# A change to a kernel

A Trainium2 kernel in raw Bass. Each change is traced through the code before it is run; then its result is given, and at the end why.

## The inputs

The reference program's inputs, by name, type and shape:

~~~text
x: float32 [32, 100, 256]
ctx_1024: float32 [32, 361, 256]
mask_BxS2_bk0: bool [32, 361]
L0_attn_WQ: float32 [16, 256, 64]
L0_attn_WK: float32 [16, 256, 64]
L0_attn_WV_down: float32 [16, 256, 64]
L0_attn_WV_up: float32 [16, 64, 256]
L0_xattn_q_w: float32 [256, 256]
L0_xattn_q_b: float32 [256]
L0_xattn_kv_w: float32 [256, 512]
L0_xattn_kv_b: float32 [512]
L0_xattn_proj_w: float32 [256, 256]
L0_xattn_proj_b: float32 [256]
L0_ffn_router_w: float32 [8, 256]
L0_ffn_gate_w: float32 [8, 704, 256]
L0_ffn_up_w: float32 [8, 704, 256]
L0_ffn_down_w: float32 [8, 256, 704]
~~~

## The kernel

This version passes the check below. Parts that the changes do not touch are left out, as marked.

~~~python
from contextlib import ExitStack
from math import prod
import concourse.bass as bass
from concourse import mybir
F32 = mybir.dt.float32
F32R = mybir.dt.float32r
U8 = mybir.dt.uint8
U32 = mybir.dt.uint32
I32 = mybir.dt.int32
ALU = mybir.AluOpType
ACT = mybir.ActivationFunctionType
AX_X = mybir.AxisListType.X
B, S, E = 32, 100, 256
KE = E // 128
# ... lines 15 to 17 left out
GB = 4
# ... lines 19 to 24 left out
PR = 96
MASK_ROW, MAX_ROW = 96, 97
CTX = [(0, 121), (121, 120), (241, 120)]
TILES = [(p, S * h0 + w * i, w) for p, (h0, n) in enumerate(PARTS)
         for w in [S * n // (4 if n == 5 else 5)] for i in range(S * n // w)]
RUNS = [(0, 0, 500), (1, 500, 500), (2, 1000, 300), (2, 1300, 300)]
# ... lines 31 to 37 left out
def wait(eng, sem, value):
    if isinstance(value, int) and value <= 0:
        return
    eng.wait_ge(sem, value)
def self_attention(nc, io, mem):
    take, take_more = mem["gate_up"], mem["down"]
    raw = lambda t: t.bitcast(F32)
    with ExitStack() as ctx:
        sb = lambda name, shape, dt=F32: ctx.enter_context(nc.sbuf_tensor(name, shape, dt))
        sem = lambda name: ctx.enter_context(nc.semaphore(name))
        bank = [ctx.enter_context(nc.psum_tensor(f"a_bank{i}", [128, 512], F32)) for i in range(8)]
# ... lines 49 to 52 left out
        ident = sb("a_ident", [128, 128])
        below = sb("a_below", [S, S])
        w = [take(128, KE, N1 * D1) for _ in range(3)]
        w_hi, w_lo = ([sb(f"a_{n}_{half}", [128, KE, N1 * D1], F32R) for n in ("wq", "wk", "wv")] for half in ("hi", "lo"))
        wu = take(128, C1, E)
        x_raw = take(128, KE, GS)
        x_hi, x_lo = (sb(f"a_x_{half}", [128, 2, KE, GS], F32R) for half in ("hi", "lo"))
# ... lines 60 to 63 left out
        neg_max = sb("a_neg_max", [S, 2, 2, GB])
# ... lines 65 to 85 left out
        q_ready, k_ready, q_evac, k_evac = (sem(n) for n in ("a_q_ready", "a_k_ready", "a_q_evac", "a_k_evac"))
# ... lines 87 to 111 left out
        def _(sp):
# ... lines 113 to 119 left out
            sp.dma_start(ident[:, :], io["ident"]).then_inc(consts_in, 16)
# ... lines 121 to 139 left out
        def _(pe):
            def project(i, ps, c, u):
                cols = slice(128 * c, 128 * c + 128)
                for j, (half, x) in enumerate(((w_hi[i], x_hi), (w_lo[i], x_hi), (w_hi[i], x_lo))):
                    for k in range(KE):
                        last = pe.matmul(ps[:, 0:GS], half[:, k, cols], x[:, u, k, :],
                                         start=(j == k == 0), stop=(j == 2 and k == KE - 1))
                return last
            def project_qk(g, c, n, u):
                if c == 0:
                    pe.wait_ge(x_split, g + 1)
                for i, ps, ready, evac in ((0, q_ps, q_ready, q_evac), (1, k_ps, k_ready, k_evac)):
# ... lines 152 to 155 left out
            def score(g, c, n, u):
                pe.wait_ge(q_evac, n + 1)
# ... lines 158 to 165 left out
            def values(g, c, n, u):
                pe.wait_ge(share_ready, n + 1)
                wait(pe, shareT_evac, n)
                for b in range(GB):
                    last = pe.transpose(share_ps[:, S * b:S * b + S], share[:, c % 2, b, :], ident[0:S, 0:S])
# ... lines 171 to 189 left out
        def _(act):
            def evacuate(g, c, n, u):
                act.wait_ge(q_ready, n + 1)
                wait(act, scores_ready, 2 * n - 2)
                for h in range(2):
                    rows = slice(64 * h, 64 * h + 64)
                    last = act.activation(q_blk[rows, c % 2, :, h, :], q_ps[rows, 0:GS].rearrange("p (b s) -> p b s", b=GB),
                                          ACT.Copy, scale=D1 ** -0.5)
                last.then_inc(q_evac, 1)
                act.wait_ge(k_ready, n + 1)
                act.activation(kT[:, c % 2, :], k_ps[:, 0:GS], ACT.Copy).then_inc(k_evac, 1)
            def exps(g, c, n, u):
                wait(act, diag_ready, n - 1)
                wait(act, share_ready, n - 1)
                for i in range(2):
                    act.wait_ge(max_ready, 2 * n + 1 + i)
                    for b in range(GB):
                        last = act.activation(probs[:, c % 2, i, b, :], scores[:, c % 2, i, b, :], ACT.Exp,
                                              bias=neg_max[:, c % 2, i, b:b + 1],
                                              accum_out=total[:, c % 2, i, b:b + 1])
                last.then_inc(exp_done, 1)
            def share_copy(g, c, n, u):
                act.wait_ge(shareT_ready, n + 1)
                wait(act, v_scaled, n - 1)
                act.activation(shareT[:, c % 2, :], share_ps[:, 0:GS], ACT.Copy, scale=1.0 / N1).then_inc(shareT_evac, 1)
            def tokens_hi(g, u):
                act.wait_ge(xT_in, 16 * g + 16)
                wait(act, v_ready, C1 * (g - 1))
                act.activation(x_hi[:, u], x_raw, ACT.Copy).then_inc(x_hi_made, 1)
# ... lines 219 to 222 left out
            for i in range(3):
                act.wait_ge(w_in[i], 16)
                act.activation(w_hi[i][:, :, :], w[i], ACT.Copy).then_inc(w_hi_made, 1)
# ... lines 226 to 228 left out
        def _(pool):
            def pick(g, c, n, u):
                pool.wait_ge(exp_done, n + 1)
                wait(pool, sums_ready, n - 1)
                eye = ident[0:S, 0:S].unsqueeze(1).to_broadcast([S, 2 * GB, S])
# ... lines 234 to 245 left out
        def _(dve):
            def mask(g, c, n, u):
# ... lines 248 to 259 left out
                for i in range(2):
                    dve.wait_ge(masked, 2 * n + 1 + i)
                    dve.tensor_reduce(neg_max[:, c % 2, i], scores[:, c % 2, i], AX_X, ALU.max,
# ... lines 263 to 308 left out
            def tokens_lo(g, u):
                dve.wait_ge(x_hi_made, g + 1)
                wait(dve, v_ready, C1 * (g - 1))
                dve.tensor_tensor(x_lo[:, u], x_raw, raw(x_hi[:, u]), ALU.subtract).then_inc(x_split, 1)
# ... lines 313 to 316 left out
            for i in range(3):
                dve.wait_ge(w_hi_made, i + 1)
                dve.tensor_tensor(w_lo[i][:, :, :], w[i], raw(w_hi[i][:, :, :]), ALU.subtract).then_inc(w_split, 1)
            dve.wait_ge(consts_in, 32)
            run(dve, [(7, add_up), (5, scale_values), (1, mask), (3, shares), (7, statistics), (8, normalize), (0, next_tokens_lo)])
def cross_attention(nc, io, mem):
    wq, wp, oh = mem["q_w"], mem["p_w"], mem["choice"]
    with ExitStack() as ctx:
        SC = S2 + S2 % 2
        raw = lambda t: t.bitcast(F32)
        sb = lambda name, shape, dt=F32: ctx.enter_context(nc.sbuf_tensor(name, shape, dt))
        sem = lambda name: ctx.enter_context(nc.semaphore(name))
        bank = [ctx.enter_context(nc.psum_tensor(f"b_bank{i}", [128, 512], F32)) for i in range(8)]
        front_ps, stream_ps, exp_ps, o_ps, misc_ps = bank[0], bank[1:4], bank[4:6], bank[6], bank[7]
        ident = sb("b_ident", [128, 128])
        q_bias, k_bias = sb("b_q_bias", [PR, 3]), sb("b_k_bias", [PR, 3])
        v_bias = mem["v_bias"]
        wk_hi, wk_lo = (sb(f"b_wk_{n}", [128, KE, 3 * PR], F32R) for n in ("hi", "lo"))
        wv_hi, wv_lo = (sb(f"b_wv_{n}", [128, KE, E], F32R) for n in ("hi", "lo"))
        block_of = sb("b_block_of", [PR, N2])
        sum_of = sb("b_sum_of", [128, 128])
        rank = sb("b_rank", [S, X])
        router = sb("b_router", [128, KE, X])
        mask_u8 = sb("b_mask_u8", [B, S2], U8)
        mask_f = mem["probs"][0:B, 0, 0:SC]
        x1_nat, x1_res = mem["x1_nat"], mem["x1_res"][:, 0, :]
        c_T = mem["c_T"]
        c_hi, c_lo = (sb(f"b_c_{n}", [128, 2, KE, SC], F32R) for n in ("hi", "lo"))
        x1_T = mem["x1_T"]
        q_T = mem["q_T"]
        qT_hi, qT_lo = (sb(f"b_qT_{n}", [PR, 3, S], F32R) for n in ("hi", "lo"))
        q_hi, q_lo = (sb(f"b_q_{n}", [PR + 2, 2, N2 * S], F32R) for n in ("hi", "lo"))
        k_hi, k_lo = (sb(f"b_k_{n}", [PR + 2, 2, 3, SC], F32R) for n in ("hi", "lo"))
        v = mem["v"].rearrange("c a (i h d) -> c a i h d", i=3, h=N2)
        neg_max = sb("b_neg_max", [125, len(TILES)])
        max_hi, max_lo = (sb(f"b_max_{n}", [8, 2, 125], F32R) for n in ("hi", "lo"))
        probs = mem["probs"]
        o_raw, inv, o_T = (mem[n][:, 0, :] for n in ("o_raw", "inv", "o_T"))
        y = sb("b_y", [S, 2, E])
        pause = sb("b_pause", [1, 1])
        stats, mv = sb("b_stats", [S, 6]), sb("b_mv", [S, 2, 2])
        veps, rstd, half = sb("b_veps", [S, 1]), sb("b_rstd", [S, 1]), sb("b_half", [S, 1])
        x2_T = mem["x2_T"]
        best, value, first = sb("b_best", [S, 1]), sb("b_value", [S, X]), sb("b_first", [S, 1])
        zeros = mem["zeros"][:, 0, :]
        zeros_out = sem("b_zeros_out")
        consts_in, mask_read, mask_made, mask_out, ones_set = (sem(n) for n in (
            "b_consts_in", "b_mask_read", "b_mask_made", "b_mask_out", "b_ones_set"))
        x1_in, mask_in, max_in = ([sem(f"b_{n}{p}") for p in range(2)] for n in ("x1_in", "mask_in", "max_in"))
        ctx_in = sem("b_ctx_in")
        res_in, x2_out = sem("b_res_in"), [sem(f"b_x2_out{p}") for p in range(2)]
        x1T_ready, x1T_evac, q_ready, q_evac, q_split, blk_ready = (sem(n) for n in (
            "b_x1T_ready", "b_x1T_evac", "b_q_ready", "b_q_evac", "b_q_split", "b_blk_ready"))
        w_hi_made, w_split, c_hi_made, c_split, k_hi_made, max_hi_made = (sem(n) for n in (
            "b_w_hi_made", "b_w_split", "b_c_hi_made", "b_c_split", "b_k_hi_made", "b_max_hi_made"))
        k_ready, k_evac, v_ready, v_evac, score_ready, max_done = (sem(n) for n in (
            "b_k_ready", "b_k_evac", "b_v_ready", "b_v_evac", "b_score_ready", "b_max_done"))
        maxT_ready, maxT_evac, shifted_ready, exp_done = (sem(n) for n in (
            "b_maxT_ready", "b_maxT_evac", "b_shifted_ready", "b_exp_done"))
        o_ready, o_evac, sums_ready, inv_ready, o_normed, y_ready = (sem(n) for n in (
            "b_o_ready", "b_o_evac", "b_sums_ready", "b_inv_ready", "b_o_normed", "b_y_ready"))
        added, stats_done, var_ready, rstd_ready, x2_ready = (sem(n) for n in (
            "b_added", "b_stats_done", "b_var_ready", "b_rstd_ready", "b_x2_ready"))
        x2T_ready, x2T_evac, logits_ready, picked = (sem(n) for n in (
            "b_x2T_ready", "b_x2T_evac", "b_logits_ready", "b_picked"))
        def run(eng, position):
            for b in range(4):
                position(b, b % 2)
            with eng.Fori(2, B // 2 - 1) as pair:
                for p in range(2):
                    position(2 * pair + p, p)
            for b in range(B - 2, B + 2):
                position(b, b % 2)
        def live(b):
# ... lines 391 to 396 stand in the diff
                (zeros[:, E:E + 1], float(B * S)))
        passes = lambda hi_a, lo_a, hi_b, lo_b: ((hi_a, hi_b), (lo_a, hi_b), (hi_a, lo_b))
        block = ctx.enter_context(nc.Block())
        @block.sync
        def _(sp):
            for dst, src in ((ident[:, :], io["ident"]), (q_bias[:, :], io["q_b"]), (k_bias[:, :], io["k_b"]),
                             (v_bias[0:CTX[0][1], 0, :], io["v_b"].partition_broadcast(CTX[0][1])), (block_of[:, :], io["block_of"]),
                             (sum_of[:, :], io["sum_of"]), (rank[:, :], io["rank"]), (router[:, :, :], io["router"]),
                             (mem["k_w"], io["k_w"]), (mem["v_w"], io["v_w"]), (wq, io["q_w"]), (wp, io["p_w"])):
                sp.dma_start(dst, src).then_inc(consts_in, 16)
            sp.dma_start(mask_u8[:, :], io["mask"]).then_inc(mask_read, 16)
            sp.wait_ge(mask_made, 2)
            sp.dma_start(io["mask_f"], mask_f[:, :]).then_inc(mask_out, 16)
            sp.wait_ge(mask_out, 16)
            sp.wait_ge(ones_set, len(ROWS))
            def load(b, p):
                if not live(b):
                    return
                wait(sp, x1T_ready, b - 1)
                sp.dma_start(x1_nat[:, p, :], io["x1"][bass.ds(b * S, S), :]).then_inc(x1_in[p], 16)
                wait(sp, shifted_ready, 12 * (b - 1))
                for part in range(3):
                    sp.dma_start(raw(k_hi[MASK_ROW:MASK_ROW + 1, p, part, :]), io["mask_f"][bass.ds(b, 1), :]).then_inc(mask_in[p], 16)
            def load_context(b):
                if live(b):
                    wait(sp, c_split, b)
                    sp.dma_start(c_T, io["ctxT"][bass.ds(b, 1)].rearrange("a p k s -> (a p) k s")).then_inc(ctx_in, 16)
            def fetch(b):
                sp.dma_start(mem["gate_up"][:, bass.ds(b * FF, 2 * FF)], io["gate_up"][bass.ds(b * 64, 128), :])\
                  .then_inc(mem["gate_up_in"], 16)
            def position(b, p):
                if live(b) and p == 0 and not (isinstance(b, int) and b == 2 * (X * KE - 1)):
                    fetch(b)
                if live(b - 1):
                    wait(sp, added, b - 1)
                    sp.dma_start(x1_res[:, :], io["x1"][bass.ds((b - 1) * S, S), :]).then_inc(res_in, 16)
                if live(b - 2):
# ... lines 434 to 436 left out
                if live(b):
                    for i, (q, m) in enumerate(((q_hi, max_hi), (q_lo, max_lo))):
                        sp.wait_ge((max_hi_made, maxT_evac)[i], 2 * b + 2)
                        sp.dma_start(raw(q[MAX_ROW:MAX_ROW + 1, p, 0:1000]).rearrange("o (t w) -> o t w", t=8),
                                     raw(m[0:8, 0, 0:125])).then_inc(max_in[p], 16)
                        sp.dma_start(raw(q[MAX_ROW:MAX_ROW + 1, p, 1000:1600]).rearrange("o (t w) -> o t w", t=5),
                                     raw(m[0:5, 1, 0:120])).then_inc(max_in[p], 16)
                load_context(b + 2)
            load(0, 0)
            load_context(0)
            load_context(1)
            sp.dma_start(io["sorted"].rearrange("(p r) e -> p r e", p=128),
                         zeros[:, :].unsqueeze(1).to_broadcast([128, NT * SLOTS // 128, E + 1])).then_inc(zeros_out, 16)
            run(sp, position)
            sp.wait_ge(zeros_out, 16)
            for p in range(2):
                sp.wait_ge(x2_out[p], 16 * (B // 2))
        @block.gpsimd
        def _(pool):
            for n, (rows, value) in enumerate(ROWS):
                pool.memset(rows, value).then_inc(ones_set, 1)
                pool.wait_ge(ones_set, n + 1)
            pool.wait_ge(consts_in, 16 * 12)
            def position(b, p):
                if live(b):
                    wait(pool, shifted_ready, 12 * (b - 1))
                for i, (blk, q) in enumerate(((q_hi, qT_hi), (q_lo, qT_lo))):
                    if live(b):
                        pool.wait_ge(q_split, 2 * b + i + 1)
                        for part, (h0, n) in enumerate(PARTS):
                            cols = blk[0:PR, p, S * h0:S * (h0 + n)].rearrange("r (h s) -> r h s", h=n)
                            pool.tensor_tensor(cols, raw(q[:, part, :]).unsqueeze(1).to_broadcast([PR, n, S]),
                                               block_of[:, h0:h0 + n].unsqueeze(2).to_broadcast([PR, n, S]),
                                               ALU.mult).then_inc(blk_ready, 1)
                    if i == 0 and live(b - 2):
                        pool.wait_ge(var_ready, b - 1)
                        pool.tensor_tensor(rstd[:, :], veps[:, :], half[:, :], ALU.pow).then_inc(rstd_ready, 1)
            run(pool, position)
        @block.tensor
        def _(pe):
            pe.wait_ge(consts_in, 16 * 12)
            pe.wait_ge(ones_set, len(ROWS))
            pe.wait_ge(w_split, 2)
            def turn_x1(b, p):
                pe.wait_ge(x1_in[p], 8 * slot(b, p))
                wait(pe, q_evac, b)
# ... lines 483 to 498 stand in the diff
                                         x1_T[:, k, :], start=(k == 0), stop=(k == KE - 1))
                last.then_inc(q_ready, 1)
            def values(b, p):
                for i, (c0, n) in enumerate(CTX):
                    pe.wait_ge(k_evac, 3 * b + i + 1)
                    for j, (c, w) in enumerate(passes(c_hi, c_lo, wv_hi, wv_lo)):
                        for k in range(KE):
                            last = pe.matmul(stream_ps[i][0:n, 0:E], c[:, p, k, c0:c0 + n], w[:, k, :],
                                             start=(j == k == 0), stop=(j == 2 and k == KE - 1))
                    last.then_inc(v_ready, 1)
            def rows(b, p, t):
                part, col, w = TILES[t]
                if t == 0:
                    pe.wait_ge(k_evac, 3 * b + 3)
                    pe.wait_ge(mask_in[p], 24 * slot(b, p))
                pe.wait_ge(blk_ready, 6 * b + part + 1)
                if t < 3:
                    pe.wait_ge(v_evac, 3 * b + t + 1)
                else:
                    pe.wait_ge(max_done, 13 * b + t - 2)
                pe.matmul(stream_ps[t % 3][0:w, 0:SC], q_hi[0:MASK_ROW + 1, p, col:col + w],
# ... lines 520 to 528 stand in the diff
                if r == j == 0:
                    pe.wait_ge(max_in[p], 32 * slot(b, p))
                    pe.wait_ge(blk_ready, 6 * b + 6)
                e = 3 * r + j
                wait(pe, exp_done, 12 * b + e - 1)
                for i, (k, q) in enumerate(passes(k_hi, k_lo, q_hi, q_lo)):
                    last = pe.matmul(exp_ps[e % 2][0:n, 0:w], k[0:MAX_ROW + 1, p, part, c0:c0 + n],
                                     q[0:MAX_ROW + 1, p, col:col + w], start=(i == 0), stop=(i == 2))
                last.then_inc(shifted_ready, 1)
            def attend(b, p, quad):
# ... lines 539 to 545 stand in the diff
                        last = pe.matmul(o_ps[32 * q:32 * q + 32, S * quad:S * quad + S], v[0:n, p, j, h, :],
                                         probs[0:n, j, S * h:S * h + S], start=(j == 0), stop=(j == 2),
                                         tile_position=(0, 32 * q))
                if quad == 3:
                    last.then_inc(o_ready, 1)
            def sums(b):
                pe.wait_ge(o_evac, b + 1)
                wait(pe, picked, 4 * (b - 1) + 2)
                pe.matmul(misc_ps[:, 0:4 * S], sum_of[:, :], o_raw, start=True, stop=True).then_inc(sums_ready, 1)
            def project(b):
                pe.wait_ge(o_normed, b + 1)
                for quad in range(4):
                    last = pe.matmul(misc_ps[0:S, 0:E], o_T[:, S * quad:S * quad + S], wp[:, quad, :],
                                     start=(quad == 0), stop=(quad == 3))
                last.then_inc(y_ready, 1)
            def turn(b, p):
                pe.wait_ge(x2_ready, b + 1)
                for k in range(KE):
                    last = pe.transpose(misc_ps[:, S * k:S * k + S], y[:, p, 128 * k:128 * k + 128], ident[0:S, 0:S])
                last.then_inc(x2T_ready, 1)
            def route(b):
                pe.wait_ge(x2T_evac, b + 1)
                for k in range(KE):
                    last = pe.matmul(misc_ps[0:S, 0:X], x2_T[:, k, :], router[:, k, :], start=(k == 0), stop=(k == KE - 1))
                last.then_inc(logits_ready, 1)
# ... lines 571 to 577 stand in the diff
                    values(b, p)
                for r in range(4):
                    for j in range(3):
                        if then:
                            shifted(b - 1, 1 - p, r, j)
                        if now and 3 * r + j >= 1:
                            rows(b, p, 3 * r + j - 1)
                    if then and r >= 1:
                        attend(b - 1, 1 - p, r - 1)
                    if old and r == 1:
                        turn(b - 2, p)
                    if old and r == 2:
                        route(b - 2)
                if now:
                    rows(b, p, 11)
                    rows(b, p, 12)
                if then:
                    attend(b - 1, 1 - p, 3)
                if live(b + 1):
# ... lines 597 to 604 stand in the diff
        def _(act):
            def exps(b, r):
                part, col, w = RUNS[r]
                for j, (c0, n) in enumerate(CTX):
                    e = 3 * r + j
                    act.wait_ge(shifted_ready, 12 * b + e + 1)
                    act.activation(probs[0:n, j, col:col + w], exp_ps[e % 2][0:n, 0:w], ACT.Exp).then_inc(exp_done, 1)
            def position(b, p):
                now, then, old = live(b), live(b - 1), live(b - 2)
                if now:
                    wait(act, shifted_ready, 12 * (b - 1))
                    for part in range(3):
                        act.wait_ge(k_ready, 3 * b + part + 1)
                        act.activation(k_hi[0:PR, p, part, :], stream_ps[part][0:PR, 0:SC], ACT.Identity,
                                       bias=k_bias[:, part:part + 1]).then_inc(k_hi_made, 1)
                if then:
                    wait(act, o_ready, b - 1)
                    exps(b - 1, 0)
                    exps(b - 1, 1)
                context_hi(b + 1, 1 - p)
                if old:
                    act.wait_ge(x2T_ready, b - 1)
                    wait(act, logits_ready, b - 2)
                    act.activation(x2_T[:, :, :], misc_ps[:, 0:KE * S].rearrange("p (k s) -> p k s", k=KE),
                                   ACT.Copy).then_inc(x2T_evac, 1)
                if then:
                    exps(b - 1, 2)
                    exps(b - 1, 3)
                    act.wait_ge(o_ready, b)
                    wait(act, o_normed, b - 1)
                    act.activation(o_raw, o_ps[:, 0:4 * S], ACT.Copy).then_inc(o_evac, 1)
                if now:
# ... lines 637 to 644 stand in the diff
                    act.wait_ge(x1T_ready, b + 1)
                    wait(act, q_ready, b)
                    act.activation(x1_T[:, :, :], front_ps[:, 0:KE * S].rearrange("p (k s) -> p k s", k=KE),
                                   ACT.Copy).then_inc(x1T_evac, 1)
            def context_hi(b, p):
                if live(b):
                    act.wait_ge(ctx_in, 16 * b + 16)
                    wait(act, v_ready, 3 * (b - 1))
                    act.activation(c_hi[:, p], c_T, ACT.Copy).then_inc(c_hi_made, 1)
            act.wait_ge(consts_in, 16 * 12)
            act.activation(wk_hi[:, :, :], mem["k_w"], ACT.Copy).then_inc(w_hi_made, 1)
            act.activation(wv_hi[:, :, :], mem["v_w"], ACT.Copy).then_inc(w_hi_made, 1)
            context_hi(0, 0)
            x1_turned(0)
            run(act, position)
        @block.vector
        def _(dve):
            dve.wait_ge(mask_read, 16)
            dve.memset(mask_f[:, S2:SC], MASKED).then_inc(mask_made, 1)
            dve.tensor_scalar(mask_f[:, 0:S2], mask_u8[:, :], MASKED, None, ALU.mult).then_inc(mask_made, 1)
            dve.wait_ge(consts_in, 16 * 12)
            dve.wait_ge(ones_set, len(ROWS))
            for i, (lo, hi, w) in enumerate(((wk_lo, wk_hi, mem["k_w"]), (wv_lo, wv_hi, mem["v_w"]))):
                dve.wait_ge(w_hi_made, i + 1)
                dve.tensor_tensor(lo[:, :, :], w, raw(hi[:, :, :]), ALU.subtract).then_inc(w_split, 1)
            def context_lo(b, p):
                if live(b):
                    dve.wait_ge(c_hi_made, b + 1)
                    wait(dve, v_ready, 3 * (b - 1))
                    dve.tensor_tensor(c_lo[:, p], c_T, raw(c_hi[:, p]), ALU.subtract).then_inc(c_split, 1)
            def keys_lo(b, p):
                wait(dve, shifted_ready, 12 * (b - 1))
                for part in range(3):
                    dve.wait_ge(k_hi_made, 3 * b + part + 1)
                    dve.scalar_tensor_tensor(out=k_lo[0:PR, p, part, :], in0=stream_ps[part][0:PR, 0:SC],
                                             scalar=k_bias[:, part:part + 1], in1=raw(k_hi[0:PR, p, part, :]),
                                             op0=ALU.add, op1=ALU.subtract).then_inc(k_evac, 1)
            def queries(b):
                dve.wait_ge(q_ready, b + 1)
                wait(dve, q_split, 2 * b)
                dve.tensor_tensor(q_T, front_ps[0:PR, 2 * S:5 * S].rearrange("r (t s) -> r t s", t=3),
                                  q_bias[:, :].unsqueeze(2).to_broadcast([PR, 3, S]), ALU.add).then_inc(q_evac, 1)
                dve.wait_ge(q_evac, b + 1)
                wait(dve, blk_ready, 6 * b)
                dve.tensor_copy(qT_hi[:, :, :], q_T).then_inc(q_split, 1)
                dve.wait_ge(q_split, 2 * b + 1)
                dve.tensor_tensor(qT_lo[:, :, :], q_T, raw(qT_hi[:, :, :]), ALU.subtract).then_inc(q_split, 1)
            def maxima_lo(b, p):
# ... lines 693 to 701 stand in the diff
                dve.tensor_scalar(y[:, p, :], y[:, p, :], mv[:, p, 0:1], rstd[:, 0:1],
                                  ALU.subtract, ALU.mult).then_inc(x2_ready, 1)
            def pick(b):
                dve.wait_ge(logits_ready, b + 1)
                logits = misc_ps[0:S, 0:X]
                wait(dve, picked, 4 * b)
                dve.tensor_reduce(best[:, :], logits, AX_X, ALU.max).then_inc(picked, 1)
                dve.wait_ge(picked, 4 * b + 1)
                dve.scalar_tensor_tensor(out=value[:, :], in0=logits, scalar=best[:, 0:1], in1=rank[:, :],
                                         op0=ALU.is_equal, op1=ALU.add).then_inc(picked, 1)
                dve.wait_ge(picked, 4 * b + 2)
                dve.tensor_reduce(first[:, :], value[:, :], AX_X, ALU.max).then_inc(picked, 1)
                dve.wait_ge(picked, 4 * b + 3)
                dve.tensor_scalar(oh[:, bass.ds(b, 1), :], value[:, :].unsqueeze(1), first[:, 0:1], None,
                                  ALU.is_equal).then_inc(picked, 1)
            def biased(b, p):
                wait(dve, o_ready, b - 1)
                for i, (c0, n) in enumerate(CTX):
                    dve.wait_ge(v_ready, 3 * b + i + 1)
                    heads = lambda t: t.rearrange("c (h d) -> c h d", h=N2)
                    dve.tensor_tensor(v[0:n, p, i, :, 0:D2], heads(stream_ps[i][0:n, 0:E]), heads(v_bias[0:n, 0, :]),
                                      ALU.add).then_inc(v_evac, 1)
            def maxima(b, t0, t1):
                if t0 == 0:
                    wait(dve, maxT_ready, b)
                for t in range(t0, t1):
                    w = TILES[t][2]
                    dve.wait_ge(score_ready, 13 * b + t + 1)
                    dve.tensor_reduce(neg_max[0:w, t:t + 1], stream_ps[t % 3][0:w, 0:S2], AX_X, ALU.max,
                                      negate=True).then_inc(max_done, 1)
            def divide(b):
                dve.wait_ge(sums_ready, b + 1)
                wait(dve, o_normed, b)
                dve.reciprocal(inv, misc_ps[:, 0:4 * S]).then_inc(inv_ready, 1)
                dve.wait_ge(inv_ready, b + 1)
                wait(dve, y_ready, b)
                dve.tensor_tensor(o_T, o_raw, inv, ALU.mult).then_inc(o_normed, 1)
            def add_up(b, p):
                dve.wait_ge(y_ready, b + 1)
                dve.wait_ge(res_in, 16 * (b + 1))
                wait(dve, x2T_ready, b - 1)
                if live(b - 2):
                    dve.wait_ge(x2_out[p], 8 * slot(b - 2, p))
                dve.tensor_tensor(y[:, p, :], misc_ps[0:S, 0:E], x1_res[:, :], ALU.add).then_inc(added, 1)
                dve.wait_ge(added, b + 1)
                dve.bn_stats(stats[:, :], y[:, p, :]).then_inc(stats_done, 1)
                dve.wait_ge(stats_done, 2 * b + 1)
                wait(dve, x2_ready, b - 1)
                dve.memset(pause[:, :], 0.0)
                dve.bn_aggr(mv[:, p, :], stats[:, :]).then_inc(stats_done, 1)
                dve.wait_ge(stats_done, 2 * b + 2)
# ... lines 753 to 758 stand in the diff
                if old:
                    add_up(b - 2, p)
                if now:
                    biased(b, p)
                    maxima(b, 0, 2)
                if old:
                    normalize(b - 2, p)
                if now:
                    maxima(b, 2, 6)
                context_lo(b + 1, 1 - p)
                if now:
                    maxima(b, 6, 9)
                if old:
                    pick(b - 2)
# ... lines 773 to 780 stand in the diff
    gu, dn, oh, gu_in = mem["gate_up"], mem["down"], mem["choice"], mem["gate_up_in"]
    with ExitStack() as ctx:
        sb = lambda name, shape, dt=F32: ctx.enter_context(nc.sbuf_tensor(name, shape, dt))
        sem = lambda name: ctx.enter_context(nc.semaphore(name))
        bank = [ctx.enter_context(nc.psum_tensor(f"c_bank{i}", [128, 512], F32)) for i in range(8)]
        gate_ps, up_ps, hT_ps, y_ps, xT_ps = bank[0:2], bank[2:4], bank[4:6], bank[6], bank[7]
        before_ps, count_ps = bank[0], bank[1]
        ident = sb("c_ident", [128, 128])
        earlier, ones = sb("c_earlier", [S, S]), sb("c_ones", [S, S])
        full, tile_no = sb("c_full", [S, CT]), sb("c_tile_no", [1, NT])
        count = sb("c_count", [S, X, B])
        upto = sb("c_upto", [S, 2, X, B])
        over = sb("c_over", [S, X, CT])
        tiles_of = sb("c_tiles_of", [S, X])
        ends = sb("c_ends", [S, 2, X])
        start = sb("c_start", [S, X])
        passed = sb("c_passed", [1, NT, X])
        expert_f, expert_of = sb("c_expert_f", [1, NT]), sb("c_expert_of", [1, NT], I32)
        place = sb("c_place", [S, B, X])
        slot_f, slot_of = sb("c_slot_f", [S, B]), sb("c_slot_of", [S, B], U32)
        number = sb("c_number", [S, B])
        x2 = sb("c_x2", [S, B, E + 1])
        x_tile = sb("c_x_tile", [SLOTS, 4, E + 1])
        x_T = sb("c_x_T", [128, 2, KE, SLOTS])
        gate = sb("c_gate", [SLOTS, 2, QF])
        hidden = sb("c_hidden", [SLOTS, 2, FF])
        h_T = sb("c_h_T", [128, FC, SLOTS])
        y = sb("c_y", [SLOTS, 2, E])
        token = sb("c_token", [SLOTS, 2], U32)
        stats, mv = sb("c_stats", [SLOTS, 6]), sb("c_mv", [SLOTS, 2, 2])
        veps, rstd, half = sb("c_veps", [SLOTS, 1]), sb("c_rstd", [SLOTS, 2]), sb("c_half", [SLOTS, 1])
        pause = sb("c_pause", [1, 1])
        consts_in, dn_in, half_set = (sem(n) for n in ("c_consts_in", "c_dn_in", "c_half_set"))
        x2_in = [sem(f"c_x2_in{i}") for i in range(4)]
        counted, math, slots_ready, experts_ready = (sem(n) for n in ("c_counted", "c_math", "c_slots_ready", "c_experts_ready"))
        numbered, scattered = sem("c_numbered"), sem("c_scattered")
        tile_in, out_out = [sem(f"c_tile_in{q}") for q in range(4)], [sem(f"c_out_out{p}") for p in range(2)]
        xT_ready, xT_evac, gate_ready, up_ready, silu_done, gated = (sem(n) for n in (
# ... lines 819 to 831 left out
        def live(j):
            return not isinstance(j, int) or 0 <= j < NT
        block = ctx.enter_context(nc.Block())
        @block.sync
        def _(sp):
            for dst, src in ((earlier[:, :], io["earlier"]), (ones[:, :], io["ones"]), (full[:, :], io["full"]),
                             (tile_no[:, :], io["tile_no"]), (ident[:, :], io["ident"])):
# ... lines 839 to 843 left out
            gu_last = gu[:, X - 1, KE - 1, :]
            sp.dma_start(gu_last, io["gate_up"][(X * KE - 1) * 128:, :]).then_inc(gu_in, 16)
            for x in range(X):
                sp.dma_start(dn[:, x], io["down"][x]).then_inc(dn_in, 16)
            def load(j, q):
                if live(j):
# ... lines 850 to 860 left out
        def _(pool):
# ... lines 862 to 872 left out
            def position(j, q):
                p = q % 2
                if live(j - 2):
                    pool.wait_ge(out_ready, j - 1)
                if live(j - 1):
                    pool.wait_ge(var_ready, j)
                    pool.tensor_tensor(rstd[:, 1 - p:2 - p], veps[:, :], half[:, :], ALU.pow).then_inc(rstd_ready, 1)
                if live(j - 2):
# ... lines 881 to 886 left out
        def _(pe):
# ... lines 888 to 893 left out
            def turn(j, q):
                pe.wait_ge(tile_in[q], 4 * (j - q + 4))
                wait(pe, xT_evac, j)
                for k in range(KE):
                    last = pe.transpose(xT_ps[:, SLOTS * k:SLOTS * k + SLOTS], x_tile[:, q, 128 * k:128 * k + 128], ident[:, :])
                last.then_inc(xT_ready, 1)
            def gate_up(j, p):
                x = expert(j)
                pe.wait_ge(xT_evac, j + 1)
                for h in range(2):
                    for ps, col, ready, freed in ((gate_ps, 0, gate_ready, silu_done), (up_ps, FF, up_ready, gated)):
                        wait(pe, freed, 2 * (j - 1) + h + 1)
                        for k in range(KE):
                            cols = slice(col + QF * h, col + QF * h + QF)
                            last = pe.matmul(ps[h][:, 0:QF], x_T[:, p, k, :],
                                             gu[:, bass.ds(x, 1), k, cols].rearrange("p a f -> p (a f)"),
                                             start=(k == 0), stop=(k == KE - 1))
                        last.then_inc(ready, 1)
            def turn_hidden(j, p):
# ... lines 913 to 915 left out
                for c in range(FC):
                    n = min(128, FF - 128 * c)
                    last = pe.transpose(hT_ps[c // 4][0:n, SLOTS * (c % 4):SLOTS * (c % 4) + SLOTS],
                                        hidden[:, p, 128 * c:128 * c + n], ident[:, :])
# ... lines 920 to 929 left out
            def position(j, q):
                p = q % 2
                if live(j - 1):
                    turn_hidden(j - 1, 1 - p)
                if live(j):
                    gate_up(j, p)
                if live(j + 1):
                    turn(j + 1, (q + 1) % 4)
                if live(j - 1):
# ... lines 939 to 942 left out
            pe.wait_ge(gu_in, 16 * X * KE)
# ... lines 944 to 946 left out
        def _(act):
            def turned_tile(j, p):
                act.wait_ge(xT_ready, j + 1)
                wait(act, up_ready, 2 * (j - 1))
                act.activation(x_T[:, p].rearrange("p k s -> p (k s)"), xT_ps[:, 0:KE * SLOTS], ACT.Copy).then_inc(xT_evac, 1)
            def position(j, q):
                p = q % 2
                if live(j - 1):
                    act.wait_ge(hT_ready, j)
                    wait(act, y_ready, j - 1)
                    act.activation(h_T[:, 4, :], hT_ps[1][:, 0:SLOTS], ACT.Copy).then_inc(hT_evac_b, 1)
                    act.activation(h_T[0:FF - 640, 5, :], hT_ps[1][0:FF - 640, SLOTS:2 * SLOTS], ACT.Copy).then_inc(hT_evac_b, 1)
                if live(j):
# ... lines 960 to 963 left out
                if live(j + 1):
# ... lines 965 to 968 left out
        def _(dve):
            steps = [0]
            def then(instruction):
# ... lines 972 to 974 left out
            def running_sum(buffers, n):
                at, step = 0, 1
                while step < n:
                    old, new = buffers(at), buffers(1 - at)
                    then(dve.tensor_copy(new(0, step), old(0, step)))
                    then(dve.tensor_tensor(new(step, n), old(step, n), old(0, n - step), ALU.add))
# ... lines 981 to 986 left out
            then(dve.tensor_copy(count[:, :, :], per_batch(count_ps[0:S, 0:B * X])))
            then(dve.tensor_copy(upto[:, 0], count[:, :, :]))
            u = running_sum(lambda i: lambda a, z: upto[:, i, :, a:z], B)
            then(dve.tensor_tensor(over[:, :, :], upto[:, u, :, B - 1:B].to_broadcast([S, X, CT]),
                                   full[:, :].unsqueeze(1).to_broadcast([S, X, CT]), ALU.is_gt))
            then(dve.tensor_reduce(tiles_of[:, :], over[:, :, :], AX_X, ALU.add))
            then(dve.tensor_copy(ends[:, 0, :], tiles_of[:, :]))
            e = running_sum(lambda i: lambda a, z: ends[:, i, a:z], X)
            then(dve.tensor_tensor(passed[:, :, :], ends[0:1, e, :].unsqueeze(1).to_broadcast([1, NT, X]),
                                   tile_no[:, :].unsqueeze(2).to_broadcast([1, NT, X]), ALU.is_le))
            then(dve.tensor_reduce(expert_f[:, :], passed[:, :, :], AX_X, ALU.add))
            dve.tensor_scalar(expert_of[:, :], expert_f[:, :], float(X - 1), None, ALU.min).then_inc(experts_ready, 1)
            then(dve.tensor_tensor(start[:, :], ends[:, e, :], tiles_of[:, :], ALU.subtract))
            then(dve.tensor_scalar(start[:, :], start[:, :], float(SLOTS), None, ALU.mult))
            turned = lambda t: t.rearrange("s x b -> s b x")
            then(dve.tensor_tensor(place[:, :, :], before_ps[0:S, 0:B * X].rearrange("s (b x) -> s b x", x=X),
                                   turned(upto[:, u]), ALU.add))
            then(dve.tensor_tensor(place[:, :, :], place[:, :, :], turned(count[:, :, :]), ALU.subtract))
            then(dve.tensor_tensor(place[:, :, :], place[:, :, :], start[:, :].unsqueeze(1).to_broadcast([S, B, X]), ALU.add))
            then(dve.tensor_tensor(place[:, :, :], place[:, :, :], oh[:, :, :], ALU.mult))
            then(dve.tensor_reduce(slot_f[:, :], place[:, :, :], AX_X, ALU.add))
            dve.tensor_copy(slot_of[:, :], slot_f[:, :]).then_inc(slots_ready, 1)
            def add_up(j, q):
                p = q % 2
                dve.wait_ge(y_ready, j + 1)
                if live(j - 2):
# ... lines 1013 to 1028 left out
            def position(j, q):
                p = q % 2
                if live(j - 1):
# ... lines 1032 to 1034 left out
                if live(j - 2):
                    normalize(j - 2, p)
                if live(j):
# ... lines 1038 to 1043 left out
                if live(j - 1):
                    add_up(j - 1, (q - 1) % 4)
            run(dve, position)
def decoder_layer(nc, io, phases="abc"):
    with ExitStack() as ctx:
        gu = ctx.enter_context(nc.sbuf_tensor("gate_up", [128, X, KE, 2 * FF], F32))
# ... lines 1050 to 1076 left out
        if "b" in phases:
            SC = S2 + S2 % 2
            late = carve(gu_flat[:, (X * KE - 2) * 2 * FF:], {"k_w": (KE, 3 * PR), "v_w": (KE, E)})
            last = rows_of(carve(gu_flat[:, (X * KE - 1) * 2 * FF:], {
                "x1_nat": (2, E), "x1_res": (1, E), "x1_T": (KE, S), "x2_T": (KE, S)}), {"x1_nat": S, "x1_res": S})
            cross_attention(nc, io, late | last | rows_of(carve(dn_flat, {
                "q_w": (KE, 3 * PR), "p_w": (4, E), "probs": (3, N2 * S), "v_bias": (1, E), "c_T": (KE, SC), "q_T": (3, S),
                "v": (2, 3 * N2 * 32), "o_raw": (1, 4 * S), "inv": (1, 4 * S), "o_T": (1, 4 * S), "zeros": (1, E + 1)}),
                {"probs": CTX[0][1], "v": CTX[0][1], "q_T": PR})
# ... lines 1086 to 1088 left out
def _constants(np):
    block_of = np.zeros((PR, N2), np.float32)
# ... lines 1091 to 1097 left out
    return {
        "ident": np.eye(128, dtype=np.float32), "below": np.tril(ones, -1), "earlier": np.triu(ones, 1), "ones": ones,
# ... lines 1100 to 1103 left out
def _arrays(np, a):
    rows = lambda w: w.reshape(-1, 128, w.shape[-1]).transpose(1, 0, 2)
    def parts(w):
        out = np.zeros((w.shape[0], len(PARTS) * PR), w.dtype)
        for i, (h0, n) in enumerate(PARTS):
            out[:, PR * i:PR * i + D2 * n] = w[:, D2 * h0:D2 * (h0 + n)]
# ... lines 1110 to 1117 left out
    return {
# ... lines 1119 to 1121 left out
        "ctxT": np.pad(a["ctx_1024"].transpose(0, 2, 1).reshape(B, KE, 128, S2).transpose(0, 2, 1, 3),
                       ((0, 0), (0, 0), (0, 0), (0, S2 % 2))),
        "mask": a["mask_BxS2_bk0"],
        "q_w": rows(parts(a["L0_xattn_q_w"])), "q_b": parts(a["L0_xattn_q_b"][None]).reshape(-1, PR).T,
        "k_w": rows(parts(a["L0_xattn_kv_w"][:, 0:E])), "k_b": parts(a["L0_xattn_kv_b"][None, 0:E]).reshape(-1, PR).T,
        "v_w": rows(a["L0_xattn_kv_w"][:, E:]), "v_b": a["L0_xattn_kv_b"][E:],
        "p_w": p_w.reshape(128, 4, E), "router": rows(a["L0_ffn_router_w"].T),
        "gate_up": gate_up.reshape(X * KE * 128, 2 * FF),
# ... lines 1130 to 1145 left out
~~~

## The check

Each version is built for the chip and then run in the instruction-level simulator with its race detector on. The run must end, and the outputs must be finite and agree with the reference within bounds. A version can fail by a data race, a semaphore race, a deadlock, NaN or inf, wrong values, a read of memory that it has not written, or a refusal by the build. The simulator fills memory that was never written with NaN and refuses most reads of bytes that still belong to an earlier tile.

## Change 1, to the kernel above

~~~diff
--- before.py
+++ after.py
@@ -391,6 +391,7 @@
             return not isinstance(b, int) or 0 <= b < B
         def slot(b, p):
             return b - p + 2
+        maxT_ps = front_ps[0:8, 2 * S:2 * S + 125], front_ps[0:5, 2 * S + 128:2 * S + 248]
         ROWS = ((v[:, :, :, :, :], 0.0), (v[:, :, :, :, D2:D2 + 1], 1.0), (raw(k_hi[PR:PR + 2, :, :, :]), 1.0),
                 (raw(k_lo[PR:PR + 2, :, :, :]), 0.0), (raw(q_hi[PR:PR + 2, :, :]), 1.0),
                 (raw(q_lo[PR:PR + 2, :, :]), 0.0), (half[:, :], -0.5), (zeros, 0.0),
@@ -483,16 +484,18 @@
                 for k in range(KE):
                     last = pe.transpose(front_ps[:, S * k:S * k + S], x1_nat[:, p, 128 * k:128 * k + 128], ident[0:S, 0:S])
                 last.then_inc(x1T_ready, 1)
-            def front(b, p):
-                pe.wait_ge(c_split, b + 1)
-                wait(pe, max_done, 13 * b)
-                for part in range(3):
-                    for i, (w, c) in enumerate(passes(wk_hi, wk_lo, c_hi, c_lo)):
-                        for k in range(KE):
-                            last = pe.matmul(stream_ps[part][0:PR, 0:SC], w[:, k, PR * part:PR * part + PR], c[:, p, k, :],
-                                             start=(i == k == 0), stop=(i == 2 and k == KE - 1))
-                    last.then_inc(k_ready, 1)
+            def keys(b, p, part):
+                if part == 0:
+                    pe.wait_ge(c_split, b + 1)
+                    wait(pe, max_done, 13 * b)
+                for i, (w, c) in enumerate(passes(wk_hi, wk_lo, c_hi, c_lo)):
+                    for k in range(KE):
+                        last = pe.matmul(stream_ps[part][0:PR, 0:SC], w[:, k, PR * part:PR * part + PR], c[:, p, k, :],
+                                         start=(i == k == 0), stop=(i == 2 and k == KE - 1))
+                last.then_inc(k_ready, 1)
+            def queries(b):
                 pe.wait_ge(x1T_evac, b + 1)
+                wait(pe, maxT_evac, 2 * b)
                 for part in range(3):
                     for k in range(KE):
                         last = pe.matmul(front_ps[0:PR, S * (2 + part):S * (3 + part)], wq[:, k, PR * part:PR * part + PR],
@@ -520,9 +523,9 @@
                           k_hi[0:MASK_ROW + 1, p, part, :], start=True, stop=True).then_inc(score_ready, 1)
             def maxima(b, p):
                 pe.wait_ge(max_done, 13 * b + 13)
-                wait(pe, o_evac, b)
-                pe.transpose(o_ps[0:8, 0:125], neg_max[0:125, 0:8], ident[0:125, 0:125])
-                pe.transpose(o_ps[0:5, 128:248], neg_max[0:120, 8:13], ident[0:120, 0:120]).then_inc(maxT_ready, 1)
+                pe.wait_ge(q_evac, b + 1)
+                pe.transpose(maxT_ps[0], neg_max[0:125, 0:8], ident[0:125, 0:125])
+                pe.transpose(maxT_ps[1], neg_max[0:120, 8:13], ident[0:120, 0:120]).then_inc(maxT_ready, 1)
             def shifted(b, p, r, j):
                 part, col, w = RUNS[r]
                 c0, n = CTX[j]
@@ -539,7 +542,7 @@
                 pe.wait_ge(exp_done, 12 * b + 3 * quad + 3)
                 if quad == 0:
                     pe.wait_ge(v_evac, 3 * b + 3)
-                    pe.wait_ge(maxT_evac, 2 * b + 2)
+                    wait(pe, o_evac, b)
                 for j, (c0, n) in enumerate(CTX):
                     for q in range(4):
                         h = 4 * quad + q
@@ -571,7 +574,13 @@
             def position(b, p):
                 now, then, old = live(b), live(b - 1), live(b - 2)
                 if now:
-                    front(b, p)
+                    keys(b, p, 0)
+                if old:
+                    sums(b - 2)
+                if now:
+                    keys(b, p, 1)
+                    keys(b, p, 2)
+                    queries(b)
                 if old:
                     project(b - 2)
                 if now:
@@ -597,8 +606,6 @@
                     turn_x1(b + 1, 1 - p)
                 if now:
                     maxima(b, p)
-                if then:
-                    sums(b - 1)
             turn_x1(0, 0)
             run(pe, position)
         @block.scalar
@@ -637,8 +644,8 @@
                     act.wait_ge(maxT_ready, b + 1)
                     if live(b - 1):
                         act.wait_ge(max_in[1 - p], 32 * slot(b - 1, 1 - p))
-                    act.activation(max_hi[0:8, 0, 0:125], o_ps[0:8, 0:125], ACT.Copy).then_inc(max_hi_made, 1)
-                    act.activation(max_hi[0:5, 1, 0:120], o_ps[0:5, 128:248], ACT.Copy).then_inc(max_hi_made, 1)
+                    act.activation(max_hi[0:8, 0, 0:125], maxT_ps[0], ACT.Copy).then_inc(max_hi_made, 1)
+                    act.activation(max_hi[0:5, 1, 0:120], maxT_ps[1], ACT.Copy).then_inc(max_hi_made, 1)
                 x1_turned(b + 1)
             def x1_turned(b):
                 if live(b):
@@ -693,9 +700,9 @@
                 dve.wait_ge(max_hi_made, 2 * b + 2)
                 if live(b - 1):
                     dve.wait_ge(max_in[1 - p], 32 * slot(b - 1, 1 - p))
-                dve.tensor_tensor(max_lo[0:5, 1, 0:120], o_ps[0:5, 128:248], raw(max_hi[0:5, 1, 0:120]),
+                dve.tensor_tensor(max_lo[0:5, 1, 0:120], maxT_ps[1], raw(max_hi[0:5, 1, 0:120]),
                                   ALU.subtract).then_inc(maxT_evac, 1)
-                dve.tensor_tensor(max_lo[0:8, 0, 0:125], o_ps[0:8, 0:125], raw(max_hi[0:8, 0, 0:125]),
+                dve.tensor_tensor(max_lo[0:8, 0, 0:125], maxT_ps[0], raw(max_hi[0:8, 0, 0:125]),
                                   ALU.subtract).then_inc(maxT_evac, 1)
             def normalize(b, p):
                 dve.wait_ge(rstd_ready, b + 1)
@@ -753,6 +760,8 @@
                 dve.tensor_scalar(veps[:, :], mv[:, p, 1:2], EPS, None, ALU.add).then_inc(var_ready, 1)
             def position(b, p):
                 now, then, old = live(b), live(b - 1), live(b - 2)
+                if old:
+                    divide(b - 2)
                 if now:
                     keys_lo(b, p)
                     queries(b)
@@ -773,8 +782,6 @@
                 if now:
                     maxima(b, 9, 13)
                     maxima_lo(b, p)
-                if then:
-                    divide(b - 1)
             context_lo(0, 0)
             run(dve, position)
 def experts(nc, io, mem):
~~~

### Trace

1. The hunks in order:
   - `maxT_ps` names two views of `front_ps` (bank 0): rows 0:8 columns 200:325, and rows 0:5 columns 328:448.
   - `front` is split into `keys(b, p, part)` and `queries(b)`. `queries` gains `wait(pe, maxT_evac, 2 * b)`.
   - PE `maxima` writes `maxT_ps` instead of `o_ps` (bank 6). Its `o_evac` wait becomes `q_evac >= b + 1`.
   - `attend` drops its `maxT_evac` wait and gains `wait(pe, o_evac, b)`.
   - PE `position` runs `sums(b - 2)` between key parts 0 and 1. The trailing `sums(b - 1)` goes.
   - The ACT `max_hi` copies read `maxT_ps`.
   - The DVE `maxima_lo` subtractions read `maxT_ps`.
   - DVE `position` starts with `divide(b - 2)`. The trailing `divide(b - 1)` goes.

2. Shapes. S = 100, so the views end at columns 325 and 448 of 512. The transposes give [8,125] and [5,120], matching the views and the `max_hi` destinations. `front_ps` is defined before `maxT_ps`. ACT and DVE may read PSUM, and each subtraction has one PSUM input. Legal.

3. Does PE overwrite live data in bank 0? `queries(b)` writes columns 200:500. For b = 0 its `maxT_evac` wait is skipped and no maxima exist yet. For b = 1 it waits for 2, both DVE reads of maxima 0. For b = 31 it waits for 62. The ACT reads precede those through `max_hi_made`. `turn_x1(b + 1)` then waits `q_evac` b+1, so the DVE read of the queries is over. `maxima(b)` follows with the same wait. Its transposes use columns 200 and up, so x1's transposed data in 0:200 stays. The Trainium skill says `first_mm` clears written bits and not data, and nothing is later accumulated onto x1. Closed for values.

4. Can PE write bank 0 while ACT reads x1 from it? ACT performs the max copies first, behind `act.wait_ge(maxT_ready, b + 1)`, and only then `x1_turned(b + 1)`. Both PE writes of that round are therefore over. The next PE write to the bank is `queries(b + 1)`, behind `pe.wait_ge(x1T_evac, b + 1)` with its own b one larger, hence x1T_evac >= b+2, and behind maxT_evac >= 2b+2. PE against either reader is ordered.

5. Do ACT and DVE meet in bank 0? After the second `max_hi` copy raises `max_hi_made` to 2b+2, the next ACT call is `x1_turned(b + 1)`:
   - `act.wait_ge(x1T_ready, b + 1)` becomes a wait for b+2. `turn_x1(b + 1)` precedes `maxima(b)` on PE, so it is already met.
   - `wait(act, q_ready, b)` becomes b+1, given by `queries(b)`, already met.
   - It then reads `front_ps[:, 0:KE * S]`, bank 0, partitions 0 to 127.

   DVE meanwhile passes `dve.wait_ge(max_hi_made, 2 * b + 2)` and reads `maxT_ps[1]`, then `maxT_ps[0]`, bank 0, partitions 0:5 and 0:8. Its other wait, `max_in[1 - p]`, was already passed by ACT.

6. Does anything order those two reads? `x1_turned` has no `maxT_evac` wait, and `maxima_lo` has no `x1T_evac` wait. `maxT_evac` is awaited by SP and by the next `queries` on PE, neither of which stands before this ACT read. For b = 0, `max_hi_made` = 2 releases DVE while ACT goes on to x1 of batch 1. The same holds at b = 16. At b = 31 `x1_turned(32)` is not live and the pair is absent. Batches 0 to 30 all have it.

7. Is a pair of reads harmful, with disjoint columns? The Trainium skill's PSUM page says two different engines on one bank and 32-partition quadrant at once collide, ScalarE reads with VectorE reads included, disjoint columns too, and that readers mostly get wrong data. Both reads use quadrant 0. The old placement kept the maxima in bank 6: DVE waited for both ACT copies, and the next ACT read of `o_ps` stood behind `attend`, which waited for `maxT_evac`. ACT's x1 read from bank 0 was then no neighbour of `maxima_lo`. The conflict is new.

8. Is `o_ps` still safe? `attend(b, ..., 0)` overwrites what ACT read for b-1. `wait(pe, o_evac, b)` counts exactly those b copies: 0 for b = 0, 31 for b = 31. The maxima no longer live there, so the removed `maxT_evac` wait protects nothing else in that bank; `shifted` has its own `max_in` wait. Closed.

9. Does the moved `sums` overwrite `misc_ps` too early? At position 2 it is `sums(0)`, needing o_evac >= 1, which ACT gives in position 1. At position 17 it is `sums(15)`: `picked` >= 4·14+2 = 58, so both of `pick(14)`'s reads of the logits are done. ACT's x2 read came before `route`. At position 33 it is `sums(31)`, and the run reaches B+1 = 33, so all 32 are made.

10. A cycle through `divide`? DVE at position b waits for `sums_ready` b-1. PE needs `keys(b, p, 0)` first, which waits on `c_split` and `max_done` of the previous DVE position, then o_evac b-1 from the previous ACT position. No wait there needs DVE's `keys_lo(b)`. ACT's later `o_normed` >= b-1 before `o_raw(b-1)` is met by `divide(b-2)`. `project(b-2)` follows the same divide. No cycle appears, and `o_raw` and `inv` are not overwritten before use.

11. Weighing. Values, counts, deadlock and storage close. The fault left is bank 0: ACT's `x1_turned(b + 1)` read against DVE's `maxima_lo(b)` reads, unordered in every batch up to 30. The forecast is a PSUM bank conflict. The doubt is whether the detector counts two reads as a conflict; if it does not, the version should pass.

Verdict before the run: it fails with a data race (chance of passing: 36 in 100).

### Result

The version failed with a data race.

~~~text
PsumBankConflict: PSUM bank conflict (core 0): DVE READ(b_bank0) and the earlier Activation READ(b_bank0) both use PSUM bank 0, partitions 0-31, and nothing orders them: the earlier instruction is Activation instruction #791 and engine DVE is only synchronized with Activation instructions through #790.
Prior Instruction I-6025 : ACT Activation wait:S[b_q_ready]>=1 out=[dt.float32@gate_up_set+21888:[[22528, 128], [1, 200]]] in=[dt.float32@b_bank0_set:[[512, 128], [1, 200]], 0, 1, 0] func=ActivationFunctionType.Copy  update:S[b_x1T_evac]++1
Current Instruction I-6542 : DVE TensorTensor wait:S[b_max_hi_made]>=2 out=[dt.float32r@b_max_lo_set+125:[[250, 5], [1, 120]]] in=[dt.float32@b_bank0_set+328:[[512, 5], [1, 120]], dt.float32@b_max_hi_set+125:[[250, 5], [1, 120]]] op=AluOpType.subtract  update:S[b_maxT_evac]++1
~~~

## Trying a fix

Steps 5 to 7 found it: DVE's `b_bank0` read at +328 (I-6542), released by `b_max_hi_made` >= 2, has no order with ACT's x1 read #791 (I-6025). A `maxT_evac` wait in `x1_turned` supplies it and keeps the maxima in bank 0.

~~~diff
--- before.py
+++ after.py
@@ -651,4 +651,5 @@
                 if live(b):
                     act.wait_ge(x1T_ready, b + 1)
+                    wait(act, maxT_evac, 2 * b)
                     wait(act, q_ready, b)
                     act.activation(x1_T[:, :, :], front_ps[:, 0:KE * S].rearrange("p (k s) -> p k s", k=KE),
~~~

`x1_turned(b + 1)` now waits for 2b+2, both DVE subtractions of batch b; `x1_turned(0)` skips the wait. `maxima_lo(b)` needs only the ACT copies already issued and SP transfers of batch b-1, so no cycle appears. The next `maxT_evac` increment follows ACT's next `max_hi` copies, hence this wait. The remaining doubt is another conflict that the first one hid, in the moved `sums` and `divide`, whose printed waits appear complete. Chance of passing: 88 in 100.

The patched version passed the check.

The run confirms that the bank 0 conflict is gone and shows none behind it, nor a deadlock; the patched version was not run on a chip. The patch is a cure: the `maxT_evac` wait really orders the two readers. It gives up their overlap, since ACT's x1 copy now follows both subtractions. The reverse order, a guarded `x1T_evac` wait at b + 2 in `maxima_lo`, is another place, untested.

## Why change 1 failed

The deciding rule is in the Trainium skill's PSUM page: two engines may not use one bank and 32-partition quadrant at once, even for two reads of disjoint columns. Before the change the maxima lay in bank 6, so bank separation alone kept ACT's x1 read apart from `maxima_lo`. A chip would be harmed whenever the reads overlap: `PSUM_COLLISION`, mostly with wrong data.

The trace in hindsight. The forecast was right. Steps 5 and 6 decided it, and they hold: they followed ACT from the second `max_hi` copy into `x1_turned(b + 1)`, found its waits already met, and found nothing ordering it against `maxima_lo`.

The result settles the doubt in step 11, whether the detector counts two reads. Step 7 had the rule already. The pass of the patched version agrees with the trace, which named no second fault.

To carry over. When a PSUM result is moved into a bank that another engine also uses, list every ACT and DVE access to that bank and quadrant, reads against reads included, and find what orders each ACT access against each DVE access. Ordering PE's writes against each reader does not order the two readers.
